# A change to a kernel

A Trainium2 kernel in Tile. Each change is traced through the code before it is run; then its result is given, and at the end why.

## The inputs

From the reference program:

~~~python
kernel_name = 'mk_conv_seq_d2_conv_nchw128_22acc5'
~~~

The reference program's inputs, by name, type and shape:

~~~text
x: float32 [4, 128, 128, 128]
L0_conv_mlp_w1: float32 [256, 128]
L0_conv_mlp_b1: float32 [256]
L0_conv_mlp_w2: float32 [128, 256]
L0_conv_mlp_b2: float32 [128]
L0_conv_in_proj_w: float32 [512, 128]
L0_conv_conv_w: float32 [256, 1, 4]
L0_conv_conv_b: float32 [256]
L0_conv_x_proj_w: float32 [40, 256]
L0_conv_dt_proj_w: float32 [256, 8]
L0_conv_dt_proj_b: float32 [256]
L0_conv_A_log: float32 [256, 16]
L0_conv_D: float32 [256]
L0_conv_out_proj_w: float32 [128, 256]
L0_conv_gn_w: float32 [128]
L0_conv_gn_b: float32 [128]
L1_conv_gn_gamma: float32 [256]
L1_conv_gn_beta: float32 [256]
L1_conv_agg_w: float32 [128, 256]
L1_conv_agg_b: float32 [128]
L1_conv_wg_w: float32 [4, 128]
L1_conv_wg_b: float32 [4]
L1_conv_filt_w: float32 [4, 128, 128, 65, 2]
L1_conv_residual_weight: float32 []
~~~

## The kernel

This version passes the check below.

~~~python
from collections import defaultdict
from contextlib import ExitStack
from functools import partial
from types import SimpleNamespace
import concourse.bass as bass
import concourse.tile as tile
from concourse import mybir
from concourse._compat import with_exitstack
F32 = mybir.dt.float32
AF = mybir.ActivationFunctionType
ALU = mybir.AluOpType
AX = mybir.AxisListType
PSUM = bass.MemoryType.PSUM
DRAM = bass.MemoryType.DRAM
P = 128
T = 512
DG = 32
SQ = 4
NP = 16
CC = 8
EPS = 1e-5
@with_exitstack
def kernel_body(ctx: ExitStack, tc: tile.TileContext, a: dict, out: bass.AP):
    nc = tc.nc
    x = a["x"]
    B, C, H, W = x.shape
    L = H * W
    NCH = L // T
    DI = a["mlp_w1T"].shape[1]
    NH = DI // P
    NS = (a["x_wT"].shape[1] - a["dt_wT"].shape[0]) // 2
    NG = NS // SQ
    ND = P // DG
    R = a["dt_wT"].shape[0]
    NX = R + 2 * NS
    KC = a["conv_wT"].shape[0]
    HALO = KC - 1
    WF = W // 2 + 1
    NF = a["wg_wT"].shape[1]
    cpool = ctx.enter_context(tc.tile_pool(name="const", bufs=1))
    dpool = ctx.enter_context(tc.tile_pool(name="dram", bufs=1, space=DRAM))
    loads = [0]
    def const(name, shape, src):
        t = cpool.tile(shape, F32, tag=name, name=name)
        eng = (nc.sync, nc.scalar)[loads[0] % 2]
        loads[0] += 1
        eng.dma_start(out=t, in_=src)
        return t
    def col(name):
        n = a[name].shape[0] // P
        return const(name, [P, n], a[name].rearrange("(j p) -> p j", p=P))
    w1 = const("w1", [P, DI], a["mlp_w1T"])
    b1 = col("mlp_b1")
    w2 = const("w2", [P, NH, C], a["mlp_w2T"].rearrange("(j p) c -> p j c", p=P))
    b2 = col("mlp_b2")
    win = const("win", [P, 2 * DI], a["in_wT"])
    cb = col("conv_b")
    wx = const("wx", [P, NH, NX], a["x_wT"].rearrange("(j p) r -> p j r", p=P))
    wdt = const("wdt", [R, DI], a["dt_wT"])
    bdt = col("dt_b")
    alog = const("alog", [P, NH * NG * ND], a["alog_q"])
    sel = const("sel", [P, DG], a["c_sel"])
    dvec = col("D")
    wo = const("wo", [P, NH, C], a["out_wT"].rearrange("(j p) c -> p j c", p=P))
    gnw = col("gn_w")
    gnb = col("gn_b")
    ident = const("ident", [P, P], a["c_ident"])
    g0 = const("g0", [P, P], a["c_g0"])
    g1 = const("g1", [P, P], a["c_g1"])
    gam = col("gn_gamma")
    bet = col("gn_beta")
    wagg = const("wagg", [P, 2, C], a["agg_wT"].rearrange("(j p) o -> p j o", p=P))
    bagg = col("agg_b")
    wwg = const("wwg", [P, NF], a["wg_wT"])
    bwg = const("bwg", [P, NF], a["wg_b"].partition_broadcast(P))
    resw = const("resw", [P, 1], a["residual_weight"].partition_broadcast(P))
    eps = cpool.tile([P, 1], F32, tag="eps", name="eps")
    nc.vector.memset(eps, EPS)
    ones = cpool.tile([P, P], F32, tag="ones", name="ones")
    nc.vector.memset(ones, 1.0)
    amat = cpool.tile([P, NH * NG * ND], F32, tag="amat", name="amat")
    nc.scalar.activation(amat, alog, AF.Exp)
    nc.vector.tensor_scalar_mul(amat, amat, -1.0)
    diag = cpool.tile([P, NH, P], F32, tag="diag", name="diag")
    for j in range(NH):
        nc.vector.tensor_scalar_mul(diag[:, j, :], ident, dvec[:, j : j + 1])
    wck = cpool.tile([P, KC, DI], F32, tag="wck", name="wck")
    with tc.tile_pool(name="taps", bufs=1) as taps:
        cwb = taps.tile([P, KC, DI], F32, tag="cwb", name="cwb")
        nc.sync.dma_start(out=cwb, in_=a["conv_wT"].partition_broadcast(P))
        for t in range(KC):
            nc.vector.tensor_mul(wck[:, t, :], win[:, 0:DI], cwb[:, t, :])
    weff0 = cpool.tile([P, C], F32, tag="weff0", name="weff0")
    nc.vector.tensor_scalar_mul(weff0, wagg[:, 0, :], gam[:, 0:1])
    nc.vector.scalar_tensor_tensor(weff0, wagg[:, 1, :], gam[:, 1:2], weff0, ALU.mult, ALU.add)
    bias0 = cpool.tile([P, 1], F32, tag="bias0", name="bias0")
    wts = [cpool.tile([P, NF], F32, tag=f"wts{b}", name=f"wts{b}") for b in range(B)]
    x1 = [dpool.tile([C, H, W], F32, tag=f"x1_{b}", name=f"x1_{b}") for b in range(B)]
    x1flat = [t.rearrange("c h w -> c (h w)") for t in x1]
    xflat = x.rearrange("b c h w -> b c (h w)")
    shared = SimpleNamespace(**{k: v for k, v in locals().items() if k not in ("ctx", "tc")})
    block0(tc, shared)
    block1(tc, shared)
def block0(tc, s):
    nc, B, NCH, NH, NS, NG, ND, R, NX, KC, HALO, C, L, NF, DI = (
        s.nc, s.B, s.NCH, s.NH, s.NS, s.NG, s.ND, s.R, s.NX, s.KC, s.HALO, s.C, s.L, s.NF, s.DI,
    )
    NT = T // P
    with ExitStack() as ctx:
        def pool(name, bufs, **kw):
            return ctx.enter_context(tc.tile_pool(name=name, bufs=bufs, **kw))
        p1 = pool("p1", 1)
        p2 = pool("p2", 2)
        hpool = pool("hb", 4)
        tiny = pool("tiny", 2)
        dbc = pool("dbc", 2, space=DRAM)
        dob = pool("dob", 2, space=DRAM)
        psp = pool("psp", 2, space=PSUM)
        psy = pool("psy", 1, space=PSUM)
        pst = pool("pst", 1, space=PSUM)
        psd = pool("psd", 2, space=PSUM)
        def psum(n):
            return psp.tile([P, T], F32, tag="pp", name=f"pp_{n}")
        pb0 = psum("bias0")
        for j in range(2):
            nc.tensor.matmul(pb0[:, 0:1], s.wagg[:, j, :], s.bet[:, j : j + 1], start=j == 0, stop=j == 1)
        nc.vector.tensor_add(s.bias0, pb0[:, 0:1], s.bagg)
        st = {}
        stats = {}
        outs = {}
        def replicated(ap):
            return ap.rearrange("d (o t) -> o d t", o=1).to_broadcast([SQ, DG, T])
        def pre(k):
            b, i = divmod(k, NCH)
            d = st[k] = {}
            ps = {}
            def load():
                xt = d["xt"] = p1.tile([P, T], F32, tag="xt", name=f"xt_{k}")
                nc.sync.dma_start(out=xt, in_=s.xflat[b, :, i * T : (i + 1) * T])
            def h1_mm():
                for j in range(NH):
                    ps["h", j] = psum(f"h1_{k}_{j}")
                    nc.tensor.matmul(ps["h", j], s.w1[:, j * P : (j + 1) * P], d["xt"], start=True, stop=True)
            def h1_act():
                d["h1"] = p1.tile([P, NH, T], F32, tag="h1", name=f"h1_{k}")
                for j in range(NH):
                    nc.scalar.activation(d["h1"][:, j, :], ps["h", j], AF.Relu, bias=s.b1[:, j : j + 1])
            def xm_mm():
                ps["xm"] = psum(f"xm_{k}")
                for j in range(NH):
                    nc.tensor.matmul(ps["xm"], s.w2[:, j, :], d["h1"][:, j, :], start=j == 0, stop=j == NH - 1)
            def xm_act():
                xm = d["xm"] = p2.tile([P, HALO + T], F32, tag="xm", name=f"xm_{k}")
                if i == 0:
                    nc.vector.memset(xm[:, 0:HALO], 0.0)
                else:
                    nc.scalar.copy(xm[:, 0:HALO], st[k - 1]["xm"][:, T : T + HALO])
                nc.scalar.activation(xm[:, HALO:], ps["xm"], AF.Identity, bias=s.b2)
            def z_mm():
                for j in range(NH):
                    ps["z", j] = psum(f"z_{k}_{j}")
                    w = s.win[:, DI + j * P : DI + (j + 1) * P]
                    nc.tensor.matmul(ps["z", j], w, d["xm"][:, HALO:], start=True, stop=True)
            def z_act():
                d["zs"] = p2.tile([P, NH, T], F32, tag="zs", name=f"zs_{k}", bufs=3)
                for j in range(NH):
                    nc.scalar.copy(d["zs"][:, j, :], ps["z", j])
            def cv_mm(j):
                ps["cv", j] = psum(f"cv_{k}_{j}")
                for t in range(KC):
                    w = s.wck[:, t, j * P : (j + 1) * P]
                    nc.tensor.matmul(ps["cv", j], w, d["xm"][:, t : t + T], start=t == 0, stop=t == KC - 1)
            def silu_act():
                u = d["u"] = p2.tile([P, NH, T], F32, tag="u", name=f"u_{k}")
                for j in range(NH):
                    nc.scalar.activation(u[:, j, :], ps["cv", j], AF.Silu, bias=s.cb[:, j : j + 1])
                nc.scalar.activation(d["zs"], d["zs"], AF.Silu)
            def xd_mm():
                ps["xd"] = psum(f"xd_{k}")
                for j in range(NH):
                    nc.tensor.matmul(
                        ps["xd"][0:NX, :], s.wx[:, j, :], d["u"][:, j, :], start=j == 0, stop=j == NH - 1
                    )
            def xd_act():
                xd = d["xd"] = p2.tile([NX, T], F32, tag="xd", name=f"xd_{k}")
                nc.scalar.copy(xd, ps["xd"][0:NX, :])
                bc = d["bc"] = dbc.tile([2, NS, T], F32, tag="bc", name=f"bc_{k}")
                nc.sync.dma_start(out=bc.rearrange("q s t -> (q s) t"), in_=xd[R:NX, :])
            def bc_load():
                for q, tag in enumerate("BC"):
                    t = d[tag] = p2.tile([P, NG - 1 + q, T], F32, tag=f"r{tag}", name=f"r{tag}_{k}")
                    for g in range(1 - q, NG):
                        rows = d["bc"][q, g * SQ : (g + 1) * SQ, :].rearrange("s (o t) -> s o t", o=1)
                        nc.sync.dma_start(out=t[:, g - 1 + q, :], in_=rows.to_broadcast([SQ, DG, T]))
            def dt_mm():
                for j in range(NH):
                    ps["dt", j] = psum(f"dt_{k}_{j}")
                    nc.tensor.matmul(
                        ps["dt", j], s.wdt[:, j * P : (j + 1) * P], d["xd"][0:R, :], start=True, stop=True
                    )
            def dt_act():
                delta = d["dn"] = p1.tile([P, NH, T], F32, tag="delta", name=f"delta_{k}")
                d["dd"] = dbc.tile([2, DI, T], F32, tag="dd", name=f"dd_{k}")
                for j in range(NH):
                    nc.scalar.activation(delta[:, j, :], ps["dt", j], AF.Softplus, bias=s.bdt[:, j : j + 1])
                for j in range(NH):
                    nc.sync.dma_start(out=d["dd"][0, j * P : (j + 1) * P, :], in_=delta[:, j, :])
            def xd_turn():
                ps["xt"] = turned(f"xdt_{k}")
                for t in range(NT):
                    nc.tensor.transpose(ps["xt"][:, t, 0:NX], d["xd"][:, t * P : (t + 1) * P], s.ident[0:NX, 0:NX])
            def xd_turn_act():
                d["xdt"] = p1.tile([P, NT, NX], F32, tag="xdt", name=f"xdt_{k}")
                nc.scalar.copy(d["xdt"], ps["xt"][:, :, 0:NX])
            def du_turn(h):
                ps["dut"] = turned(f"dut_{k}_{h}")
                for t in range(2):
                    for j in range(NH):
                        at = (2 * h + t) * P
                        nc.tensor.transpose(
                            ps["dut"][:, 2 * t + j, :], d["dn"][:, j, at : at + P], s.ident
                        )
            def bt_act(h, n0, n1):
                if h == n0 == 0:
                    d["bt"] = p2.tile([P, NT, NH * ND, SQ, DG], F32, tag="bt", name=f"bt_{k}")
                for n in range(n0, n1):
                    t, q = divmod(n, SQ)
                    src = ps["dut"][:, 2 * t : 2 * t + 2, :].rearrange("p j (g d) -> p (j g) d", d=DG)
                    nc.scalar.activation(
                        d["bt"][:, 2 * h + t, :, q, :], src, AF.Copy, scale=d["xdt"][:, 2 * h + t, R + q : R + q + 1]
                    )
            def du_pool(j):
                du = d["dn"][:, j, :]
                nc.gpsimd.tensor_tensor(du, du, d["u"][:, j, :], ALU.mult)
                nc.sync.dma_start(out=d["dd"][1, j * P : (j + 1) * P, :], in_=du)
            def rep_load(j):
                for q, tag in enumerate(("delta", "du")):
                    t = d[tag, j] = p2.tile([P, ND, T], F32, tag=f"r{tag}", name=f"r{tag}_{k}_{j}")
                    for g in range(ND):
                        r = j * P + g * DG
                        nc.sync.dma_start(out=t[:, g, :], in_=replicated(d["dd"][q, r : r + DG, :]))
            return [
                (-9, "pe", load), (-7, "pe", h1_mm), (-6, "act", h1_act), (-5, "pe", xm_mm), (-4, "act", xm_act),
                (-3, "pe", z_mm), (-2, "act", z_act), (-1, "pe", partial(cv_mm, 0)), (0, "pe", partial(cv_mm, 1)),
                (2, "act", silu_act), (3, "pe", xd_mm), (4, "act", xd_act), (5, "pe", dt_mm), (5, "act", bc_load),
                (6, "act", dt_act), (7, "pool", partial(du_pool, 0)), (8, "pool", partial(du_pool, 1)),
                (9, "act", partial(rep_load, 0)), (16, "pe", partial(rep_load, 1)),
                (5, "pe", xd_turn), (5, "act", xd_turn_act), (9, "pe", partial(du_turn, 0)),
                (9, "act", partial(bt_act, 0, 0, 2)), (10, "act", partial(bt_act, 0, 2, 4)),
                (11, "act", partial(bt_act, 0, 4, 8)), (12, "pe", partial(du_turn, 1)),
                (12, "act", partial(bt_act, 1, 0, 2)), (13, "act", partial(bt_act, 1, 2, 6)),
                (14, "act", partial(bt_act, 1, 6, 8)),
            ]
        def turned(n):
            return pst.tile([P, NT, P], F32, tag="pt", name=f"pt_{n}")
        def place(r, p):
            return (p - r) % ND
        def dbu(u):
            k, r = divmod(u, NH * NG)
            j, r = divmod(r, NG)
            d = st[k]
            hb = d["hb", j, r] = hpool.tile([P, ND, T], F32, tag="hb", name=f"hb_{k}_{j}_{r}")
            p = 1
            while p < NG:
                m = place(r, p)
                n = min(NG - p, ND - m)
                nc.gpsimd.tensor_tensor(
                    hb[:, p : p + n, :], d["du", j][:, m : m + n, :], d["B"][:, p - 1 : p - 1 + n, :], ALU.mult
                )
                p += n
        def pair(n):
            k, r = divmod(n, NP)
            u, p = divmod(r, ND // 2)
            j, r = divmod(u, NG)
            return k, j, r, 2 * p
        def dbu_turn(n):
            k, j, r, p = pair(n)
            d = st[k]
            ps = d["ps", j, r, p] = psd.tile([P, 2, T], F32, tag="da", name=f"ps_{k}_{j}_{r}_{p}")
            if p == 0:
                for t in range(NT):
                    src = d["bt"][:, t, j * ND + place(r, 0), :, :].rearrange("p s d -> p (s d)")
                    nc.tensor.transpose(ps[:, 0, t * P : (t + 1) * P], src, s.ident)
        def exps(n):
            k, j, r, p = pair(n)
            d = st[k]
            for q in range(2):
                m = place(r, p + q)
                if p + q:
                    da = d["ps", j, r, p][:, q, :]
                else:
                    da = d["da0"] = p2.tile([P, T], F32, tag="da", name=f"da_{k}_{j}_{r}")
                c = (j * NG + p + q) * ND + m
                nc.scalar.activation(da, d["delta", j][:, m, :], AF.Exp, scale=s.amat[:, c : c + 1])
        def scans(n):
            k, j, r, p = pair(n)
            d = st[k]
            hb = d["hb", j, r][:, p : p + 2, :]
            ps = d.pop(("ps", j, r, p))
            dve = p > 0 and not (k % 2 and j == 1 and r == 2)
            last = d["last", j, r, p] = tiny.tile([P, 2], F32, tag=f"st{j}_{r}_{p}", name=f"st_{k}_{j}_{r}_{p}")
            h = ps if dve else p2.tile([P, 2, T], F32, tag="h", name=f"h_{k}_{j}_{r}_{p}")
            for q in range(2):
                da, b = (ps, hb[:, q, :]) if p + q else (d.pop("da0"), ps[:, q, :])
                da = da[:, q, :] if p + q else da
                init = 0.0 if k % NCH == 0 else st[k - 1]["last", j, r, p][:, q : q + 1]
                nc.vector.tensor_tensor_scan(h[:, q, :], da, b, init, ALU.mult, ALU.add)
            eng = nc.vector if dve else nc.gpsimd
            eng.tensor_tensor(hb, h, d["C"][:, p : p + 2, :], ALU.mult)
            nc.scalar.copy(last, h[:, :, T - 1])
        def sums(u):
            k, r = divmod(u, NH * NG)
            j, r = divmod(r, NG)
            d = st[k]
            if r == 0:
                y = d["y", j] = psy.tile([P, T], F32, tag="y", name=f"y_{k}_{j}")
                nc.tensor.matmul(y, s.diag[:, j, :], d["u"][:, j, :], start=True, stop=False)
            y = d["y", j]
            for p in range(ND):
                m = place(r, p)
                nc.tensor.matmul(
                    y[m * DG : (m + 1) * DG, :], s.sel, d["hb", j, r][:, p, :], start=False, stop=r == NG - 1
                )
        def post(k):
            b, i = divmod(k, NCH)
            d = st[k]
            def gate(j):
                nc.vector.tensor_mul(d["zs"][:, j, :], d["zs"][:, j, :], d["y", j])
            def o_mm():
                d["po"] = psum(f"o_{k}")
                for j in range(NH):
                    nc.tensor.matmul(d["po"], s.wo[:, j, :], d["zs"][:, j, :], start=j == 0, stop=j == NH - 1)
            def o_act():
                if i == 0:
                    stats[b] = tiny.tile([P, NCH, 6], F32, tag="stats", name=f"stats_{b}")
                    outs[b] = dob.tile([C, L], F32, tag="ob", name=f"ob_{b}")
                d["o"] = p2.tile([P, T], F32, tag="o", name=f"o_{k}", bufs=3)
                nc.scalar.copy(d["o"], d["po"])
                nc.sync.dma_start(out=outs[b][:, i * T : (i + 1) * T], in_=d["o"])
            def o_stats():
                nc.vector.bn_stats(stats[b][:, i, :], d["o"])
                st.pop(k - 1, None)
            return [
                (26, "gate", partial(gate, 0)), (34, "gate", partial(gate, 1)), (35, "pe", o_mm), (36, "act", o_act),
                (50, "dve", o_stats),
            ]
        def group_norm(b, mat, which, stat, at, then):
            g = {}
            def small(n, m=1):
                g[n] = tiny.tile([P, m], F32, tag=n, name=f"{n}_{which}_{b}")
                return g[n]
            def aggregate():
                nc.vector.bn_aggr(small("mv", 2), stat().rearrange("p n q -> p (n q)"))
            def mean_mm():
                ps = g["ps"] = psum(f"gm_{which}_{b}")
                nc.tensor.matmul(ps[:, 0:1], mat, g["mv"][:, 0:1], start=True, stop=True)
            def spread_act():
                mv = g["mv"]
                nc.scalar.copy(small("mean"), g["ps"][:, 0:1])
                q = small("q")
                nc.scalar.activation(q, mv[:, 0:1], AF.Square, scale=-1.0, bias=g["mean"])
                nc.scalar.activation(q, q, AF.Identity, bias=mv[:, 1:2])
            def var_mm():
                ps = g["ps"] = psum(f"gv_{which}_{b}")
                nc.tensor.matmul(ps[:, 0:1], mat, g["q"], start=True, stop=True)
            def root_act():
                nc.scalar.activation(small("rstd"), g["ps"][:, 0:1], AF.Sqrt, bias=s.eps)
            def invert():
                nc.vector.reciprocal(g["rstd"], g["rstd"])
                then(g["mean"], g["rstd"])
            return [
                (at, "dve", aggregate), (at, "end", mean_mm), (at + 1, "act", spread_act), (at + 3, "pe", var_mm),
                (at + 3, "act", root_act), (at + 3, "dve", invert),
            ]
        def finish(b):
            g = {}
            def start(mean, rstd):
                for n in ("scale", "bias"):
                    g[n] = tiny.tile([P, 1], F32, tag=n, name=f"{n}_{b}")
                nc.scalar.activation(g["scale"], s.gnw, AF.Identity, scale=rstd)
                nc.scalar.activation(g["bias"], mean, AF.Identity, scale=g["scale"])
                nc.scalar.activation(g["bias"], g["bias"], AF.Identity, scale=-1.0, bias=s.gnb)
                g["stat"] = tiny.tile([P, NCH, 6], F32, tag="stats1", name=f"stats1_{b}")
            def norm_load(i):
                xr = g["x", i] = p2.tile([P, T], F32, tag="xr", name=f"xr_{b}_{i}")
                o = g["o", i] = p2.tile([P, T], F32, tag="o", name=f"of_{b}_{i}", bufs=3)
                nc.sync.dma_start(out=xr, in_=s.xflat[b, :, i * T : (i + 1) * T])
                nc.sync.dma_start(out=o, in_=outs[b][:, i * T : (i + 1) * T])
            def norm_act(i):
                nc.scalar.activation(g["o", i], g["o", i], AF.Silu, bias=g["bias"], scale=g["scale"])
            def norm_mm(i):
                g["px", i] = psum(f"xr_{b}_{i}")
                nc.tensor.matmul(g["px", i], s.ident, g.pop(("x", i)), start=True, stop=True)
            def norm_dve(i):
                o = g.pop(("o", i))
                nc.vector.tensor_add(o, o, g.pop(("px", i)))
                nc.vector.bn_stats(g["stat"][:, i, :], o)
                nc.sync.dma_start(out=s.x1flat[b][:, i * T : (i + 1) * T], in_=o)
            def middle(mean, rstd):
                g["mean"] = mean
                g["weff"] = tiny.tile([P, C], F32, tag="weff", name=f"weff_{b}")
                nc.scalar.activation(g["weff"], s.weff0, AF.Identity, scale=rstd)
                g["acc"] = tiny.tile([P, NCH], F32, tag="acc", name=f"acc_{b}")
            def bias_mm():
                g["ps"] = psum(f"bv_{b}")
                nc.tensor.matmul(g["ps"][:, 0:1], g["weff"], g["mean"], start=True, stop=True)
            def bias_act():
                g["bv"] = tiny.tile([P, 1], F32, tag="bv", name=f"bv_{b}")
                nc.scalar.activation(g["bv"], g["ps"][:, 0:1], AF.Identity, scale=-1.0, bias=s.bias0)
            def agg_load(i):
                x1 = g["x1", i] = p2.tile([P, T], F32, tag="xr", name=f"x1_{b}_{i}")
                nc.sync.dma_start(out=x1, in_=s.x1flat[b][:, i * T : (i + 1) * T])
            def agg_mm(i):
                ps = g["pa", i] = psum(f"agg_{b}_{i}")
                nc.tensor.matmul(ps, g["weff"], g.pop(("x1", i)), start=True, stop=True)
            def agg_act(i):
                ps = g.pop(("pa", i))
                nc.scalar.activation(ps, ps, AF.Relu, bias=g["bv"], accum_out=g["acc"][:, i : i + 1])
            def pool_dve():
                g["pooled"] = tiny.tile([P, 1], F32, tag="pooled", name=f"pooled_{b}")
                nc.vector.reduce_sum(g["pooled"], g["acc"], axis=AX.X)
            def pool_act():
                g["pbc"] = tiny.tile([P, P], F32, tag="pbc", name=f"pbc_{b}")
                nc.scalar.activation(g["pbc"], s.ones, AF.Identity, scale=g["pooled"])
            def logits_mm():
                g["ps"] = psum(f"lg_{b}")
                nc.tensor.matmul(g["ps"][:, 0:NF], g["pbc"], s.wwg, start=True, stop=True)
            def logits_dve():
                lg = g["lg"] = tiny.tile([P, NF], F32, tag="lg", name=f"lg_{b}")
                mx = g["mx"] = tiny.tile([P, 1], F32, tag="mx", name=f"mx_{b}")
                nc.vector.scalar_tensor_tensor(lg, g["ps"][:, 0:NF], 1.0 / L, s.bwg, ALU.mult, ALU.add)
                nc.vector.reduce_max(mx, lg, axis=AX.X)
            def softmax_act():
                mx, lg = g["mx"], g["lg"]
                nc.scalar.mul(mx, mx, -1.0)
                total = g["total"] = tiny.tile([P, 1], F32, tag="total", name=f"total_{b}")
                nc.scalar.activation(lg, lg, AF.Exp, bias=mx, accum_out=total)
            def softmax_dve():
                nc.vector.reciprocal(g["total"], g["total"])
            def weights_act():
                nc.scalar.activation(s.wts[b], g["lg"], AF.Identity, scale=g["total"])
            todo = group_norm(b, s.g0, 0, lambda: stats[b], NP + 7, start)
            for i in range(NCH):
                c = (2 + i // 2) * NP
                r = i % 2
                todo += [
                    (c - 3 + r, "pe", partial(norm_load, i)), (c + 2, "act", partial(norm_act, i)),
                    (c + 7, "pe", partial(norm_mm, i)), (c + 8, "gate", partial(norm_dve, i)),
                ]
            c += NP
            todo += group_norm(b, s.g1, 1, lambda: g["stat"], c - 8, middle)
            todo += [(c - 4, "pe", bias_mm), (c - 4, "act", bias_act)]
            for i in range(NCH):
                todo += [
                    (c + 4, "dve", partial(agg_load, i)), (c + 7, "pe", partial(agg_mm, i)),
                    (c + 8, "act", partial(agg_act, i)),
                ]
                c += NP * (i % 2)
            return todo + [
                (c, "dve", pool_dve), (c + 1, "act", pool_act), (c + 4, "pe", logits_mm), (c + 4, "dve", logits_dve),
                (c + 5, "act", softmax_act), (c + 6, "dve", softmax_dve), (c + 7, "act", weights_act),
            ]
        n_chunks = B * NCH
        todo = defaultdict(list)
        for k in range(n_chunks):
            for at, phase, f in pre(k) + post(k):
                todo[at + (k - 1) * NP, phase].append(f)
        for b in range(B):
            for at, phase, f in finish(b):
                todo[at + (b + 1) * NCH * NP, phase].append(f)
        for n in range(n_chunks * NP):
            todo[n - 1, "exps"].append(partial(exps, n))
            todo[n - 1, "turn"].append(partial(dbu_turn, n))
            todo[n, "scans"].append(partial(scans, n))
            if n % 2 == 0:
                todo[n - 2, "dbu"].append(partial(dbu, n // 2))
            else:
                todo[n + 2, "sums"].append(partial(sums, n // 2))
        slots = [n for n, _ in todo]
        with tc.manual_schedule():
            for n in range(min(slots), max(slots) + 1):
                for phase in ("sums", "turn", "pe", "exps", "act", "pool", "dbu", "gate", "scans", "dve", "end"):
                    for f in todo[n, phase]:
                        f()
def block1(tc, s):
    nc, B, C, H, W, WF, NF = s.nc, s.B, s.C, s.H, s.W, s.WF, s.NF
    filt = s.a["filt_w"].rearrange("f c h w q -> h f c (w q)")
    with ExitStack() as ctx:
        def pool(name, bufs, **kw):
            return ctx.enter_context(tc.tile_pool(name=name, bufs=bufs, **kw))
        p1 = pool("fc", 1)
        p2 = pool("f2", 2)
        p3 = pool("f3", 3)
        psa = pool("psa", 2, space=PSUM)
        psx = pool("psx", 2, space=PSUM)
        psz = pool("psz", 2, space=PSUM)
        pso = pool("pso", 2, space=PSUM)
        def const(name, shape):
            t = p1.tile(shape, F32, tag=name, name=name)
            nc.sync.dma_start(out=t, in_=s.a[name])
            return t
        fh = const("c_fh", [H, 2 * H])
        fwr = const("c_fwr", [W, 2 * WF])
        fwi = const("c_fwi", [W, 2 * WF])
        ihc = const("c_ihc", [H, H])
        ihs = const("c_ihs", [H, H])
        iw = const("c_iw", [W, W])
        def load(c0):
            ft = p2.tile([H, NF, CC, 2 * WF], F32, tag="ft", name=f"ft_{c0}")
            for f in range(NF):
                nc.sync.dma_start(out=ft[:, f], in_=filt[:, f, c0 : c0 + CC, :])
            return ft
        def load_x(c0, b):
            xt = p3.tile([H, CC, W], F32, tag="xt1", name=f"xt1_{c0}_{b}", bufs=4)
            nc.sync.dma_start(out=xt, in_=s.x1[b][c0 : c0 + CC].rearrange("c h w -> h c w"))
            return xt
        def forward(c0, b, ft, xt):
            n = f"{c0}_{b}"
            wb = p2.tile([H, CC, 2 * WF], F32, tag="wb", name=f"wb_{n}")
            nc.vector.tensor_scalar_mul(wb, ft[:, 0], s.wts[b][0:H, 0:1])
            for f in range(1, NF):
                nc.vector.scalar_tensor_tensor(wb, ft[:, f], s.wts[b][0:H, f : f + 1], wb, ALU.mult, ALU.add)
            xs = p2.tile([H, CC, 2, WF], F32, tag="xs", name=f"xs_{n}")
            for m in range(0, CC, 2):
                pa = psa.tile([W, 2, 2 * H], F32, tag="pa", name=f"pa_{n}_{m}")
                for q in range(2):
                    nc.tensor.matmul(pa[:, q, :], xt[:, m + q, :], fh, start=True, stop=True)
                sa = p3.tile([W, 2, 2 * H], F32, tag="sa", name=f"sa_{n}_{m}")
                nc.scalar.copy(sa, pa)
                px = psx.tile([H, 2, 2 * WF], F32, tag="px", name=f"px_{n}_{m}")
                for q in range(2):
                    nc.tensor.matmul(px[:, q, :], sa[:, q, 0:H], fwr, start=True, stop=False)
                    nc.tensor.matmul(px[:, q, :], sa[:, q, H:], fwi, start=False, stop=True)
                nc.scalar.copy(xs[:, m : m + 2].rearrange("h c q k -> h c (q k)"), px)
            return wb, xs
        def multiply(c0, b, wb, xs):
            n = f"{c0}_{b}"
            def t(tag, k=WF):
                return p2.tile([H, CC, k], F32, tag=tag, name=f"{tag}_{n}")
            wv = wb.rearrange("h c (k q) -> h c k q", q=2)
            wre, wim = wv[:, :, :, 0], wv[:, :, :, 1]
            sq = p2.tile([H, CC, 2, WF], F32, tag="sq", name=f"sq_{n}")
            nc.scalar.activation(sq, xs, AF.Square)
            re, im = t("re"), t("im")
            nc.gpsimd.tensor_tensor(re, sq[:, :, 0, :], sq[:, :, 1, :], ALU.subtract)
            nc.vector.scalar_tensor_tensor(im, xs[:, :, 0, :], 2.0, xs[:, :, 1, :], ALU.mult, ALU.mult)
            rr, ii, ri, ir = t("rr"), t("ii"), t("ri"), t("ir")
            nc.gpsimd.tensor_tensor(rr, re, wre, ALU.mult)
            nc.vector.tensor_tensor(ii, im, wim, ALU.mult)
            nc.gpsimd.tensor_tensor(ri, re, wim, ALU.mult)
            nc.vector.tensor_tensor(ir, im, wre, ALU.mult)
            y1, y2 = t("y1", W), t("y2", W)
            nc.vector.tensor_tensor(y1[:, :, 0:WF], rr, ii, ALU.subtract)
            nc.gpsimd.tensor_tensor(y1[:, :, WF:], ri[:, :, 1 : WF - 1], ir[:, :, 1 : WF - 1], ALU.add)
            nc.vector.tensor_tensor(y2[:, :, 0:WF], ri, ir, ALU.add)
            nc.gpsimd.tensor_tensor(y2[:, :, WF:], ii[:, :, 1 : WF - 1], rr[:, :, 1 : WF - 1], ALU.subtract)
            return y1, y2
        def inverse(c0, b, xt, y1, y2):
            n = f"{c0}_{b}"
            ot = p2.tile([H, CC, W], F32, tag="ot", name=f"ot_{n}")
            for m in range(0, CC, 4):
                pz = psz.tile([W, 4, H], F32, tag="pz", name=f"pz_{n}_{m}")
                for q in range(4):
                    nc.tensor.matmul(pz[:, q, :], y1[:, m + q, :], ihc, start=True, stop=False)
                    nc.tensor.matmul(pz[:, q, :], y2[:, m + q, :], ihs, start=False, stop=True)
                sz = p3.tile([W, 4, H], F32, tag="sz", name=f"sz_{n}_{m}")
                nc.scalar.copy(sz, pz)
                po = pso.tile([H, 4, W], F32, tag="po", name=f"po_{n}_{m}")
                for q in range(4):
                    nc.tensor.matmul(po[:, q, :], sz[:, q, :], iw, start=True, stop=True)
                nc.vector.scalar_tensor_tensor(
                    ot[:, m : m + 4], xt[:, m : m + 4], s.resw[0:H], po, ALU.mult, ALU.add
                )
            nc.sync.dma_start(out=s.out[b, c0 : c0 + CC].rearrange("c h w -> h c w"), in_=ot)
        units = [(c0, b) for c0 in range(0, C, CC) for b in range(B)]
        fts = {0: load(0)}
        xts = {units[0]: load_x(*units[0])}
        spectra = {}
        for n in range(len(units) + 1):
            if n + 1 < len(units):
                c0, b = units[n + 1]
                if c0 not in fts:
                    fts[c0] = load(c0)
                xts[c0, b] = load_x(c0, b)
            if n < len(units):
                c0, b = units[n]
                spectra[c0, b] = forward(c0, b, fts[c0], xts[c0, b])
            if n:
                u = units[n - 1]
                y1, y2 = multiply(*u, *spectra.pop(u))
                inverse(*u, xts.pop(u), y1, y2)
def _layout(inputs):
    import numpy as np
    v = {k: np.asarray(x) for k, x in inputs.items()}
    p0 = {k[len("L0_conv_"):]: x for k, x in v.items() if k.startswith("L0_conv_")}
    p1 = {k[len("L1_conv_"):]: x for k, x in v.items() if k.startswith("L1_conv_")}
    _, C, H, W = v["x"].shape
    out = {
        "x": v["x"],
        "mlp_w1T": p0["mlp_w1"].T,
        "mlp_w2T": p0["mlp_w2"].T,
        "in_wT": p0["in_proj_w"].T,
        "conv_wT": p0["conv_w"][:, 0, :].T,
        "alog_q": p0["A_log"].reshape(2, 4, 32, 4, 4).transpose(4, 2, 0, 3, 1).reshape(128, 32),
        "x_wT": p0["x_proj_w"].T,
        "dt_wT": p0["dt_proj_w"].T,
        "dt_b": p0["dt_proj_b"],
        "out_wT": p0["out_proj_w"].T,
        "agg_wT": p1["agg_w"].T,
        "wg_wT": p1["wg_w"].T,
        "residual_weight": p1["residual_weight"].reshape(1),
    }
    for k in ("mlp_b1", "mlp_b2", "conv_b", "D", "gn_w", "gn_b"):
        out[k] = p0[k]
    for k in ("gn_gamma", "gn_beta", "agg_b", "wg_b", "filt_w"):
        out[k] = p1[k]
    def groups(n):
        g = np.arange(C) // (C // n)
        return (g[:, None] == g[None, :]) * (n / C)
    def angle(n, rows, cols):
        return 2 * np.pi * ((np.asarray(rows)[:, None] * np.asarray(cols)[None, :]) % n) / n
    h, w, k = np.arange(H), np.arange(W), np.arange(W // 2 + 1)
    ah, aw, ai = angle(H, h, h), angle(W, w, k), angle(W, k, w)
    twice = np.where((k == 0) | (k == W // 2), 1.0, 2.0)[:, None]
    consts = {
        "c_ident": np.eye(C),
        "c_sel": np.tile(np.eye(32), (4, 1)),
        "c_g0": groups(4),
        "c_g1": groups(16),
        "c_fh": np.concatenate([np.cos(ah), -np.sin(ah)], 1) / np.sqrt(H),
        "c_fwr": np.concatenate([np.cos(aw), -np.sin(aw)], 1) / np.sqrt(W),
        "c_fwi": np.concatenate([np.sin(aw), np.cos(aw)], 1) / np.sqrt(W),
        "c_ihc": np.cos(ah) / np.sqrt(H),
        "c_ihs": -np.sin(ah) / np.sqrt(H),
        "c_iw": np.concatenate([twice * np.cos(ai), -2.0 * np.sin(ai[1:-1])], 0) / np.sqrt(W),
    }
    out |= {k: np.asarray(x, np.float32) for k, x in consts.items()}
    return {k: np.ascontiguousarray(x) for k, x in out.items()}
def kernel(**inputs):
    import numpy as _np
    import concourse.bacc as _bacc
    from concourse.bass_utils import run_bass_kernel_spmd as _run
    nc = _bacc.Bacc("TRN2", target_bir_lowering=False, num_devices=1)
    arrays, args = {}, {}
    for name, v in _layout(inputs).items():
        arrays[f"in_{name}"] = v
        args[name] = nc.dram_tensor(f"in_{name}", v.shape, mybir.dt.from_np(v.dtype), kind="ExternalInput").ap()
    shape = arrays["in_x"].shape
    out = nc.dram_tensor("out_0", shape, F32, kind="ExternalOutput").ap()
    with tile.TileContext(nc) as tc:
        kernel_body(tc, args, out)
    r = _run(nc, [arrays], core_ids=[0])
    return _np.asarray(r.results[0]["out_0"])
~~~

## The check

Each version is built for the chip and then run in the instruction-level simulator with its race detector on. The run must end, and the outputs must be finite and agree with the reference within bounds. A version can fail by a data race, a semaphore race, a deadlock, NaN or inf, wrong values, a read of memory that it has not written, or a refusal by the build. The simulator fills memory that was never written with NaN and refuses most reads of bytes that still belong to an earlier tile. Tile gives a tile its slot at its first write; tiles of one tag take their slots in the order in which the code first writes them, while other ready work may be reordered; a deadlock over slots is found when the kernel is built.

## Change 1, to the kernel above

~~~diff
--- before.py
+++ after.py
@@ -242,14 +242,14 @@
             return [
                 (-9, "pe", load), (-7, "pe", h1_mm), (-6, "act", h1_act), (-5, "pe", xm_mm), (-4, "act", xm_act),
                 (-3, "pe", z_mm), (-2, "act", z_act), (-1, "pe", partial(cv_mm, 0)), (0, "pe", partial(cv_mm, 1)),
-                (2, "act", silu_act), (3, "pe", xd_mm), (4, "act", xd_act), (5, "pe", dt_mm), (5, "act", bc_load),
-                (6, "act", dt_act), (7, "pool", partial(du_pool, 0)), (8, "pool", partial(du_pool, 1)),
-                (9, "act", partial(rep_load, 0)), (16, "pe", partial(rep_load, 1)),
-                (5, "pe", xd_turn), (5, "act", xd_turn_act), (9, "pe", partial(du_turn, 0)),
-                (9, "act", partial(bt_act, 0, 0, 2)), (10, "act", partial(bt_act, 0, 2, 4)),
-                (11, "act", partial(bt_act, 0, 4, 8)), (12, "pe", partial(du_turn, 1)),
-                (12, "act", partial(bt_act, 1, 0, 2)), (13, "act", partial(bt_act, 1, 2, 6)),
-                (14, "act", partial(bt_act, 1, 6, 8)),
+                (2, "act", silu_act), (3, "pe", xd_mm), (4, "act", xd_act), (5, "pe", dt_mm), (5, "pe", xd_turn),
+                (5, "act", bc_load), (6, "act", dt_act), (7, "act", xd_turn_act), (7, "pool", partial(du_pool, 0)),
+                (7, "pool", partial(du_pool, 1)), (8, "turn", partial(du_turn, 0)), (9, "act", partial(rep_load, 0)),
+                (8, "pool", partial(bt_act, 0, 0, 3)), (9, "act", partial(bt_act, 0, 3, 4)),
+                (10, "act", partial(bt_act, 0, 4, 7)), (11, "act", partial(bt_act, 0, 7, 8)),
+                (12, "turn", partial(du_turn, 1)), (12, "act", partial(bt_act, 1, 0, 3)),
+                (13, "act", partial(bt_act, 1, 3, 4)), (14, "act", partial(bt_act, 1, 4, 8)),
+                (16, "pe", partial(rep_load, 1)),
             ]
         def turned(n):
             return pst.tile([P, NT, P], F32, tag="pt", name=f"pt_{n}")
@@ -341,7 +341,7 @@
                 nc.vector.bn_stats(stats[b][:, i, :], d["o"])
                 st.pop(k - 1, None)
             return [
-                (26, "gate", partial(gate, 0)), (34, "gate", partial(gate, 1)), (35, "pe", o_mm), (36, "act", o_act),
+                (26, "gate", partial(gate, 0)), (34, "gate", partial(gate, 1)), (36, "pe", o_mm), (36, "act", o_act),
                 (50, "dve", o_stats),
             ]
         def group_norm(b, mat, which, stat, at, then):
@@ -479,7 +479,7 @@
         slots = [n for n, _ in todo]
         with tc.manual_schedule():
             for n in range(min(slots), max(slots) + 1):
-                for phase in ("sums", "turn", "pe", "exps", "act", "pool", "dbu", "gate", "scans", "dve", "end"):
+                for phase in ("turn", "sums", "pe", "exps", "act", "pool", "dbu", "gate", "scans", "dve", "end"):
                     for f in todo[n, phase]:
                         f()
 def block1(tc, s):
~~~

### Trace

1. The hunks.
 - Pre list: `xd_turn` stays at (5, "pe"). `xd_turn_act` moves from 5 to (7, "act"), and `du_pool(1)` from 8 to 7. `du_turn(0)` goes from (9, "pe") to (8, "turn"), and `du_turn(1)` from (12, "pe") to (12, "turn"). The `bt_act` ranges are recut, the first at (8, "pool"). `rep_load(1)` keeps slot 16. Buffers: PSUM tag "pt", SBUF "xdt", "bt", "delta", DRAM "dd".
 - Post list: `o_mm` moves from 35 to 36, "pe". It touches PSUM tag "pp", "zs" and `wo`.
 - Phase tuple: "turn" precedes "sums". This touches the PE order between tags "da" and "y".

2. Do the recut ranges still cover all of "bt"? For h=0: 0-3, 3-4, 4-7, 7-8. For h=1: 0-3, 3-4, 4-8. Each half covers n=0..7 once, with `divmod(n, SQ)` giving t=0,1 and q=0..3. Allocation stays behind `if h == n0 == 0`, which only `bt_act(0, 0, 3)` meets, and it is the first call. Coverage is complete.

3. Is `ps["dut"]` set before each use, and is the single "pt" buffer free in time?
 - Slot 5 pe: `xd_turn` writes pt. Slot 7 act: `xd_turn_act` copies it to xdt.
 - Slot 8 turn: `du_turn(0)` takes pt, with the reader already emitted. Slot 8 pool comes later in the tuple: `bt_act(0,0,3)` reads pt and xdt, both written.
 - Slots 9, 10 and 11 act finish half 0. Slot 12 turn: `du_turn(1)` rebinds and rewrites pt; slots 12, 13 and 14 act read it.
 - The next chunk's `xd_turn` is at 21. The lifetimes are disjoint in the written order, and no engine waits for something behind itself. xdt, with one buffer, is last read at 14 and next written at 23.

4. Does `du_turn(0)` see du rather than delta? `dt_act` writes `dn` at 6 act. Both `du_pool` calls overwrite it at 7 pool: `nc.gpsimd.tensor_tensor(du, du, d["u"][:, j, :], ALU.mult)`. The transpose at 8 turn follows both in program order, so Tile gives it a read-after-write wait. Moving `du_pool(1)` to 7 is what makes j=1 valid; at 8 pool it would have come after the transpose.

5. Could the earlier `du_pool(1)` damage the delta that goes to `dd[0]`? Those DMAs are issued in `dt_act` at 6, so the in-place write gets a write-after-read wait. The Trainium skill's DMA page says completion semaphores, not queue order, establish this; Tile generates that wait from the access history. On the sync queue the delta store precedes the du store, and Pool waits only on the former, so no circle arises. `rep_load(0)` at 9 follows both du stores.

6. Is "bt" finished before its consumer? `dbu_turn(16k)` is emitted at slot 16k-1, which is at=15 in chunk k's own frame; the last `bt_act` is at 14. For k=0, `bt_act(1, 4, 8)` runs at slot -2 and `dbu_turn(0)` at -1. With two buffers, chunk k's bt at 8 needs chunk k-2's, whose last turn was in the preceding chunk frame. That closes.

7. Does turn before sums deadlock on "da" (bufs 2)? Take odd slot s.
 - `dbu_turn(s+1)` has p=0 and puts transposes on PE. Its slot must be released by `scans(s-1)`, emitted at slot s-1.
 - That scan's C multiply writes hb of pair s-1. Sums at slot s handles u=(s-3)/2, pairs s-3 and s-2. Example s=9: the transpose for n=10 waits for `scans(8)`, while sums takes u=3, pairs 6 and 7.
 - Could `scans(8)` need sums(3)? Its hb is u=4, filled by `dbu(4)` at slot 6, and it reuses u=0's buffer, released by sums(0) at slot 3. It does not.
 - Even slots hold no sums and no PE work from `dbu_turn` (p=2 only names the tile), so `du_turn` at 8 and 12 swaps with nothing there.

8. What of the accumulator y, one buffer? j=0 sums end at 16k+9, `gate(0)` is at 16k+10, and j=1 starts at 16k+11. j=1 ends at 16k+17, `gate(1)` is at 16k+18, and the next chunk starts at 16k+19. Gate (DVE) waits for PE at slot 9, whose transposes wait for DVE at slot 8: that points backwards. Do inserted transposes break the accumulation bits? They write tags "da" and "pt", in other banks; the skill's PSUM page limits a `first_mm` clear to the bank it writes. The order inside y's own group is unchanged: diag with start=True, then `start=False`.

9. Now "pp", two buffers, with `o_mm` at slot 20+16k, the frame of pre(k+2) at=4. Before, slot 3 held o_mm then xd_mm; now xd_mm is at 3 and o_mm at 4.
 - cv0 and cv1 were read by `silu_act` at 2, so xd and o take their slots.
 - ACT at slot 4: post(k) was appended before pre(k+2), hence `o_act` then `xd_act`. Does `o_act` have its input? PE emits o_mm in slot 4 pe, before act, and `d["po"]` is set. `gate(1)` at 18 has already produced zs.
 - dt0 and dt1 at 5 pe need xd and o released; both readers were at 4.

10. What when `logits_mm` shares slot 4 pe? It is appended after post, so PE does o_mm, then lg. lg takes o's slot and waits for `o_act`, which sits ahead of `xd_act` and needs o_mm, already ahead of lg on PE. The exps(5) ahead of them on ACT needs `scans(3)` only. The chain ends. dt1 then reuses lg's slot after `logits_dve` at slot 4 dve, which depends on exps emitted at slot 3. No loop.

11. Is zs still intact at the later `o_mm`? "zs" has bufs=3; zs_{k+3} is first written at 16(k+3)-18 = 16k+30, after 16k+20. `o_stats` at 50 and the first `aggregate` at NCH*16+23 follow the unchanged `o_act`; for the last chunk `o_stats` is at NCH*16+18.

12. Engine legality: `bt_act` in the "pool" phase still calls `nc.scalar.activation`, so GpSimd never touches PSUM; the phase name only sets emission order. Shapes and pool sizes are unchanged, with PSUM at 2+1+1+4 = 8 banks.

13. Weighing: no fault was found. The riskiest new access is `du_turn(0)` reading `dn` at 8 "turn", closed by `(7, "pool", partial(du_pool, 1))`. Next is the three-tile crowd on "pp" at slot 4, closed by the o, then lg, order on PE. What remains is the hidden behaviour of `manual_schedule`. The forecast is a pass.

Verdict before the run: it passes the check (chance of passing: 91 in 100).

### Result

The version passed the check. It also gave the right result on a Trainium2 chip.

## Why change 1 passed

A near version deadlocked:

~~~text
DeadlockException: Deadlock detected!
Tile pp_gm_0_1_24517 (needed by I-24518, InstMatmult from kernel.py::356) is waiting for a slot of tag 'pp' of pool 'psp' (bufs=2); all of that tag's slots are held by pp_agg_0_30_24497, pp_agg_0_31_24499.
Tile rdelta_66_1_24726 (needed by I-24727, InstDMACopy from kernel.py::241) is waiting for a slot of tag 'rdelta' of pool 'p2' (bufs=2); all of that tag's slots are held by rdelta_65_1_24324, rdelta_66_0_24562.
If the tiles on a line above must be live at the same time, raise bufs= for their tag or give some of them another tag.
  line 650, in kernel: with tile.TileContext(nc) as tc:
~~~

From that version to this one:

~~~diff
--- before.py
+++ after.py
@@ -246,5 +246,5 @@
                 (5, "act", bc_load), (6, "act", dt_act), (7, "act", xd_turn_act), (7, "pool", partial(du_pool, 0)),
                 (7, "pool", partial(du_pool, 1)), (8, "turn", partial(du_turn, 0)), (9, "act", partial(rep_load, 0)),
-                (8, "act", partial(bt_act, 0, 0, 3)), (9, "act", partial(bt_act, 0, 3, 4)),
+                (8, "pool", partial(bt_act, 0, 0, 3)), (9, "act", partial(bt_act, 0, 3, 4)),
                 (10, "act", partial(bt_act, 0, 4, 7)), (11, "act", partial(bt_act, 0, 7, 8)),
                 (12, "turn", partial(du_turn, 1)), (12, "act", partial(bt_act, 1, 0, 3)),
@@ -480,5 +480,5 @@
         with tc.manual_schedule():
             for n in range(min(slots), max(slots) + 1):
-                for phase in ("sums", "turn", "pe", "exps", "act", "pool", "dbu", "gate", "scans", "dve", "end"):
+                for phase in ("turn", "sums", "pe", "exps", "act", "pool", "dbu", "gate", "scans", "dve", "end"):
                     for f in todo[n, phase]:
                         f()
~~~

The riskiest place is schedule position 8 of a chunk frame, closed by `(8, "pool", partial(bt_act, 0, 0, 3))`.

`agg_mm` runs at c+7, "pe", and fills both `psp` slots. `mean_mm` of the next batch runs at 7, "end". The tiles named in the message, `pp_agg_0_30`, `pp_agg_0_31` and `pp_gm_0_1`, meet at slot 1047 if NCH is 32, as those indices imply. That is position 7 of chunk 66's frame.

The PE order is then gm, followed at 8, "turn", by `du_turn(0)`. gm needs the slot that `agg_act` frees at 8, "act".

In the near version `bt_act(0, 0, 3)` was also in "act". `pre(k)` is appended before `finish(b)`, so ACT met it first. That closed a cycle: `bt_act` waits for `du_turn`, which is behind gm on PE. gm waits for `agg_act`, which is behind `bt_act` on ACT. The `rdelta` line is likely a consequence, since the reads of `delta` by `exps` stall on the same ACT order.

Here "pool" comes after "act" in the tuple, so `agg_act` is emitted first, although the instruction still runs on ACT. The phase swap does not matter at this even slot, which has no `sums`. The rule comes from the code's emission order and the message's slot wait.

The trace in hindsight. The verdict came without the real risk: no step placed `agg_act` against `bt_act` at position 8, or gm at 7, "end". Step 3 claimed that no engine waits for something behind itself after following only "pt". Step 10 followed "pp" only at position 4, and step 12 noted that the phase name sets emission order but did not use it. Step 13 ranked other accesses as riskiest.

The conclusions of steps 6 to 11 hold. The result settles step 13's doubt about `manual_schedule` for this version.

To carry over. When work moves in a hand-ordered schedule, list everything emitted at that position on each engine, including rare batch-boundary work. Then follow each wait for a slot of a shared tag through the in-order engines, using the append order within a phase.
